# A change to a kernel

A Trainium2 kernel in Tile for eight cores. Each change is traced through the code before it is run; then its result is given, and at the end why.

## The inputs

From the reference program:

~~~python
kernel_name = 'mk_recurrent_d1_jaxref_r8_5aaa19'
_drawn_inputs = setup_float32
def setup_float32(seed: int=0):
    np.random.seed(seed)
    _w = jnp.asarray
    def _L0_attn_setup():
        import jax, jax.numpy as jnp
        import numpy as np
        KEY_DIM = 128
        SCALE = KEY_DIM ** (-0.5)
        key = jax.random.key(0)
        k1, k2, k3, k4 = jax.random.split(key, 4)
        B, S, E = (4, 256, 128)
        x = jax.random.normal(k1, (B, S, E), dtype=jnp.float32)
        WQ = jax.random.normal(k2, (KEY_DIM, E), dtype=jnp.float32) * E ** (-0.5)
        WK = jax.random.normal(k3, (KEY_DIM, E), dtype=jnp.float32) * E ** (-0.5)
        WV = jax.random.normal(k4, (KEY_DIM, E), dtype=jnp.float32) * E ** (-0.5)
        return {'x': x, 'WQ': WQ, 'WK': WK, 'WV': WV}
    _L0_attn_in = _L0_attn_setup()
    def _L0_ffn_setup():
        import jax, jax.numpy as jnp
        import numpy as np
        EPS = 1e-06
        N_EXPERTS = 8
        def _rms_norm(x, scale, eps=EPS):
            mean_sq = jnp.mean(x.astype(jnp.float32) ** 2, axis=-1, keepdims=True)
            s = scale.astype(jnp.float32) * jax.lax.rsqrt(mean_sq + eps)
            return x * s.astype(x.dtype)
        def _dist2(x, y):
            nx = jnp.sum(x ** 2, axis=-1)[..., :, None]
            ny = jnp.sum(y ** 2, axis=-1)[..., None, :]
            return nx + ny - 2.0 * (x @ y.T)
        key = jax.random.key(0)
        ks = jax.random.split(key, 5)
        dim, hidden, E = (128, 256, N_EXPERTS)
        x = jax.random.normal(ks[0], (4, 256, dim), dtype=jnp.float32)
        scale = jnp.ones((dim,), dtype=jnp.float32)
        centroids = jax.random.normal(ks[1], (E, dim), dtype=jnp.float32)
        up_w = jax.random.normal(ks[2], (E, dim, hidden * 2), dtype=jnp.float32) * dim ** (-0.5)
        down_w = jax.random.normal(ks[3], (E, hidden, dim), dtype=jnp.float32) * hidden ** (-0.5)
        return {'x': x, 'scale': scale, 'centroids': centroids, 'up_w': up_w, 'down_w': down_w}
    _L0_ffn_in = _L0_ffn_setup()
    _d = {'L0_attn_x': _L0_attn_in['x'], 'L0_attn_WQ': _L0_attn_in['WQ'], 'L0_attn_WK': _L0_attn_in['WK'], 'L0_attn_WV': _L0_attn_in['WV'], 'L0_ffn_scale': _L0_ffn_in['scale'], 'L0_ffn_centroids': _L0_ffn_in['centroids'], 'L0_ffn_up_w': _L0_ffn_in['up_w'], 'L0_ffn_down_w': _L0_ffn_in['down_w']}
    _x0 = _d['L0_attn_x']
    _d['L0_attn_x'] = jax.random.normal(jax.random.fold_in(jax.random.key(0), 1), (4, 512, 128), dtype=_x0.dtype)
    del _x0
    return _d
def setup_float32(seed=0):
    import zlib
    import numpy as np
    out = dict(_drawn_inputs(seed))
    spreads = {'L0_ffn_scale': (1.0, 0.2)}
    factors = {}
    for name, (base, spread) in spreads.items():
        noise = np.random.default_rng([zlib.crc32(name.encode()), seed]).standard_normal(out[name].shape)
        drawn = base * np.exp(spread * noise) if base else spread * noise
        out[name] = jnp.asarray(drawn.astype(out[name].dtype))
    for name, factor in factors.items():
        out[name] = (out[name] * factor).astype(out[name].dtype)
    return out
def setup_inputs():
    return {k: jnp.asarray(v).astype(jnp.bfloat16) for k, v in setup_float32(0).items()}
~~~

## The kernel

This version passes the check below.

~~~python
from contextlib import ExitStack
import concourse.bass as bass
import concourse.tile as tile
from concourse import mybir
from concourse.libnrt import PhysicalAddress
from concourse.replica_groups import get_dma_mask_from_physical
BF = mybir.dt.bfloat16
F32 = mybir.dt.float32
ALU = mybir.AluOpType
ACT = mybir.ActivationFunctionType
AX = mybir.AxisListType
NEG = -1.0e30
SCALE = 128.0 ** -0.5
def input_shard_spec():
    return {"L0_attn_x": (("core_a", "core_b"), None, None)}
def kernel(tc, ins, outs):
    nc = tc.nc
    x, out = ins["L0_attn_x"], outs[0]
    wq, wk, wv = ins["L0_attn_WQ"], ins["L0_attn_WK"], ins["L0_attn_WV"]
    scale, cent = ins["L0_ffn_scale"], ins["L0_ffn_centroids"]
    up, down = ins["L0_ffn_up_w"], ins["L0_ffn_down_w"]
    mm = nc.tensor.matmul
    dve, act, gp, pe = nc.vector, nc.scalar, nc.gpsimd, nc.tensor
    with ExitStack() as es:
        pool = es.enter_context(tc.sbuf_pool(name="sb", bufs=1))
        ps = es.enter_context(tc.psum_pool(name="ps", bufs=1))
        def sb(shape, dt, name):
            return pool.tile(shape, dt, name=name)
        def bank(tag, name, dt=F32):
            return ps.tile([128, 512 if dt == F32 else 1024], dt, name=name, tag=tag)
        def fl(ap):
            return ap.rearrange("p a b -> p (a b)")
        every = [sb([128, 8, 128], BF, f"every{i}") for i in range(2)]
        res = [sb([128, 128], BF, f"res{i}") for i in range(2)]
        with tc.manual_schedule():
            x_sb = sb([128, 4, 128], BF, "x_sb")
            cent_sb = sb([128, 128], BF, "cent_sb")
            sc_d = sb([128, 1], BF, "sc_d")
            wqk = sb([128, 2, 128], BF, "wqk")
            wv_sb = sb([128, 128], BF, "wv_sb")
            up_sb = sb([128, 8, 512], BF, "up_sb")
            dn_sb = sb([128, 8, 2, 128], BF, "dn_sb")
            one = sb([128, 128], BF, "one")
            dve.memset(one[:], 1.0)
            dve.memset(cent_sb[:], 0.0)
            nc.sync.dma_start(out=x_sb[:].rearrange("p (h q) e -> p h (q e)", q=2), in_=x.rearrange("b (h p q) e -> p (b h) (q e)", p=128, q=2))
            act.preload_act_table_set("natural_log_exp_and_others")
            act.dma_start(out=sc_d[:], in_=scale.rearrange("(d o) -> d o", o=1))
            nc.sync.dma_start(out=cent_sb[0:8, :], in_=cent[:, :])
            act.dma_start(out=wqk[:, 0, :], in_=wq[:, :])
            nc.sync.dma_start(out=wqk[:, 1, :], in_=wk[:, :])
            nc.sync.dma_start(out=wv_sb[:], in_=wv[:, :])
            nc.sync.dma_start(out=up_sb[:, 0:4], in_=up[0:4].rearrange("e d h -> d e h"))
            nc.sync.dma_start(out=up_sb[:, 4:8], in_=up[4:8].rearrange("e d h -> d e h"))
            nc.sync.dma_start(out=dn_sb[:], in_=down.rearrange("e (p k) d -> p e k d", k=2))
            zero = sb([128, 128], BF, "zero")
            dve.memset(zero[:], 0.0)
            mone = sb([128, 128], BF, "mone")
            dve.memset(mone[:], -1.0)
            hneg = sb([128, 128], BF, "hneg")
            dve.memset(hneg[:], -0.5)
            eps = sb([128, 1], F32, "eps")
            dve.memset(eps[:], 1e-11)
            mhalf = sb([128, 2], F32, "mhalf")
            dve.memset(mhalf[:], -0.5)
            vpar = dve.partition_id() % 2
            ident = sb([128, 128], BF, "ident")
            gp.affine_select(out=ident[:], in_=one[:], pattern=[[1, 128]], compare_op=ALU.is_equal, fill=0.0, base=0, channel_multiplier=-1)
            mS = sb([128, 3, 128], BF, "mS")
            for k, op in ((0, ALU.is_gt), (1, ALU.is_ge)):
                gp.affine_select(out=mS[:, k], in_=zero[:], pattern=[[-1, 128]], compare_op=op, fill=NEG, base=0, channel_multiplier=1)
            ident2 = sb([128, 128], BF, "ident2")
            gp.tensor_scalar(ident2[:], ident[:], 2.0, None, ALU.mult)
            scf = sb([128, 1], F32, "scf")
            gp.tensor_copy(scf[:], sc_d[:])
            own = lambda i: bass.ds(vpar + 2 * i, 1)
            xv = x_sb[:].rearrange("p (i q) d -> p i q d", q=2)
            fill_t = bank("P5", "fill")
            def warm(n, w=512):
                for _ in range(n):
                    mm(fill_t[:, 0:w].rearrange("p (a b) -> p a b", b=32), lhsT=one[:], rhs=one[:, 0:32].rearrange("p (a b) -> p a b", a=1).broadcast_to([128, w // 32, 32]), start=True, stop=True)
            warm(4)
            S = [bank(f"S{i}", f"S{i}") for i in range(2)]
            def prefill(i, q):
                c = 256 * i + 128 * q
                mm(S[i][:, c:c + 128], lhsT=ident[:], rhs=mS[:, 1 + q, :], start=(q == 0), stop=False, skip_group_check=True)
            dve.tensor_copy(mS[:, 2], mS[:, bass.ds(vpar, 1), :])
            for i in range(2):
                prefill(i, 0)
                prefill(i, 1)
            xl = sb([128, 4, 128], BF, "xl")
            st = sb([128, 4, 6], F32, "st")
            mv = sb([128, 4, 2], F32, "mv")
            chl = sb([128, 2, 8], BF, "chl")
            c2 = sb([128, 8], F32, "c2")
            sq = sb([128, 8], F32, "sq")
            shl = sb([128, 2, 8], BF, "shl")
            xoT = sb([128, 2, 128], BF, "xoT")
            lnv = sb([128, 2], F32, "lnv")
            rr = sb([128, 2], F32, "rr")
            nbx = sb([128, 2], F32, "nbx")
            ve = sb([128, 4], F32, "ve")
            rs = sb([128, 4], F32, "rs")
            nb = sb([128, 4], F32, "nb")
            w2 = sb([128, 2, 2, 8], F32, "w2")
            uw = sb([128, 2, 8], F32, "uw")
            lg = sb([128, 2, 8], F32, "lg")
            lmax = sb([128, 2, 1], F32, "lmax")
            oh = sb([128, 2, 8], BF, "oh")
            xr = sb([128, 2, 128], BF, "xr")
            xn = sb([128, 4, 128], BF, "xn")
            xrT = sb([128, 2, 128], BF, "xrT")
            xnT = sb([128, 4, 128], BF, "xnT")
            wvT = sb([128, 128], BF, "wvT")
            A = sb([128, 128], BF, "A")
            M = sb([128, 2, 4, 128], BF, "M")
            xre = sb([128, 2, 8, 128], BF, "xre")
            zT = sb([128, 256], BF, "zT")
            nm = sb([128, 2], F32, "nm")
            tiles = {"S0": S[0], "S1": S[1]}
            def pt(name, dt=F32):
                if name not in tiles:
                    tiles[name] = bank(tags[name], name, dt)
                return tiles[name]
            tg = sb([128, 2, 2, 128], F32, "tg")
            ug = sb([128, 2, 2, 128], F32, "ug")
            ac = sb([128, 2, 2, 128], BF, "ac")
            ae = sb([128, 2, 2, 8, 128], BF, "ae")
            gf = sb([128, 2, 128], BF, "gf")
            o_sb = sb([128, 2, 128], BF, "o_sb")
            rsum = sb([128, 2], F32, "rsum")
            rinv = sb([128, 2], F32, "rinv")
            pr = sb([128, 2, 4, 128], BF, "pr")
            pT = sb([128, 2, 4, 128], BF, "pT")
            uT = sb([128, 2, 128], BF, "uT")
            engines = {"A": act, "D": dve, "G": gp, "P": pe}
            def copy(eng, dst, src, scale=None):
                if eng is act:
                    act.activation(dst, src, ACT.Copy, scale=1.0 if scale is None else scale)
                elif scale is None:
                    eng.tensor_copy(dst, src)
                else:
                    eng.tensor_scalar(dst, src, scale, None, ALU.mult)
            def bn(e, j):
                dve.bn_stats(out=st[:, j], in_=x_sb[:, own(j), :] if j < 2 else xl[:, j])
            def agg(e, j):
                dve.bn_aggr(out=mv[:, j], in_=st[:, j])
            def take(e, h):
                dve.tensor_copy(xl[:, 2 * h:2 * h + 2].rearrange("p i (q d) -> p i q d", q=1), xv[:, :, bass.ds(vpar * -1 + 1 if h else vpar, 1), :])
            def var_eps(e, h):
                gp.tensor_scalar(ve[:, 2 * h:2 * h + 2], mv[:, 2 * h:2 * h + 2, 1], 1e-5, None, ALU.add)
            def var_pow(e, h):
                gp.tensor_tensor(rs[:, 2 * h:2 * h + 2], ve[:, 2 * h:2 * h + 2], mhalf[:], ALU.pow)
            def rms_ln(e):
                act.activation(lnv[:], mv[:, 0:2, 1], ACT.Ln, bias=eps[:], scale=1.0 + 1e-6)
            def rms_exp(e):
                act.activation(mv[:, 0:2, 1], lnv[:], ACT.Exp, scale=0.5)
            def rms_inv(e):
                if e is act:
                    act.activation(rr[:], lnv[:], ACT.Exp, scale=-0.5)
                else:
                    dve.reciprocal(rr[:], mv[:, 0:2, 1])
            def exp_table(e):
                act.preload_act_table_set("exp_and_others")
            def rms_bias(e):
                dve.scalar_tensor_tensor(nbx[:], mv[:, 0:2, 0], -1.0, rr[:], ALU.mult, ALU.mult)
            def norm_bias(e, h):
                dve.scalar_tensor_tensor(nb[:, 2 * h:2 * h + 2], mv[:, 2 * h:2 * h + 2, 0], -1.0, rs[:, 2 * h:2 * h + 2], ALU.mult, ALU.mult)
            def standardize(e, dst, j, r, b):
                if e is act:
                    act.activation(dst, xl[:, j], ACT.Identity, bias=b, scale=r)
                else:
                    e.tensor_scalar(dst, xl[:, j], mv[:, j, 0:1], r, ALU.subtract, ALU.mult)
            def rms(e, i):
                standardize(e, xr[:, i], i, rr[:, i:i + 1], nbx[:, i:i + 1])
            def norm(e, j):
                standardize(e, xn[:, j], j, rs[:, j:j + 1], nb[:, j:j + 1])
            first = set()
            def mm_part(tile, c, lhsT, rhs):
                mm(pt(tile)[:, c:c + 8], lhsT=lhsT, rhs=rhs, start=tile not in first, stop=True, skip_group_check=True)
                first.add(tile)
            def cent_t(e, k):
                pe.transpose(pt("p_c2" if k else "p_c", BF)[:, 0:8], cent_sb[:], ident[:, 0:8])
            def cent_hi(e):
                dve.tensor_tensor(chl[:, 0], pt("p_c")[:, 0:8], sc_d[:].broadcast_to([128, 8]), ALU.mult)
            def cent_full(e):
                dve.tensor_tensor(c2[:], pt("p_c")[:, 0:8], sc_d[:].broadcast_to([128, 8]), ALU.mult)
            def cent_lo(e):
                dve.tensor_tensor(chl[:, 1], c2[:], chl[:, 0], ALU.subtract)
            def sq_hi(e):
                act.activation(shl[:, 0], pt("p_c2")[:, 0:8], ACT.Square)
            def sq_full(e):
                act.activation(sq[:], pt("p_c2")[:, 0:8], ACT.Square)
            def sq_lo(e):
                e.tensor_tensor(shl[:, 1], sq[:], shl[:, 0], ALU.subtract)
            def sum_mm(e, k):
                mm_part("p_n", 0, mone[:], chl[:, k])
            def norm_mm(e, k):
                mm_part("p_n", 8, hneg[:], shl[:, k])
            def x_t(e, i):
                pe.transpose(pt("p_x", BF)[:, 128 * i:128 * i + 128], xl[:, i], ident[:])
            def x_tc(e):
                copy(e, fl(xoT[:]), pt("p_x")[:, 0:256])
            def logit_mm(e, k):
                for i in range(2):
                    mm_part("p_l", 8 * i, xoT[:, i], chl[:, k])
            def offsets(e):
                dve.tensor_tensor(w2[:], pt("p_n")[:, 0:16].rearrange("p (o s e) -> p o s e", o=1, s=2).broadcast_to([128, 2, 2, 8]), mv[:, 0:2].rearrange("p i (s o) -> p i s o", o=1).broadcast_to([128, 2, 2, 8]), ALU.mult)
            def offset(e):
                dve.tensor_tensor(uw[:], w2[:, :, 0], w2[:, :, 1], ALU.add)
            def logits(e):
                dve.tensor_tensor(lg[:], pt("p_l")[:, 0:16].rearrange("p (i e) -> p i e", i=2), uw[:], ALU.add)
            def gate_max(e):
                dve.tensor_reduce(lmax[:, :, 0], lg[:], AX.X, ALU.max)
            def one_hot(e):
                dve.tensor_tensor(oh[:], lg[:], lmax[:].broadcast_to([128, 2, 8]), ALU.is_ge)
            def norm_t(e, j):
                pe.transpose(pt("p_xo" if j < 2 else "p_xt", BF)[:, 128 * (j % 2):128 * (j % 2) + 128], xn[:, j], ident[:])
            def norm_tc(e, h):
                copy(e, xnT[:, h:4:2], pt("p_xt" if h else "p_xo")[:, 0:256].rearrange("p (j t) -> p j t", j=2))
            def rms_t(e, i):
                pe.transpose(pt("p_r", BF)[:, 128 * i:128 * i + 128], xr[:, i], ident[:])
            def rms_tc(e, i):
                copy(e, xrT[:, i], pt("p_r")[:, 128 * i:128 * i + 128], scf[:])
            def mask(e, i, e0):
                for x_ in range(e0, e0 + 4):
                    pe.transpose(pt(f"pm{i}", BF)[:, 128 * x_:128 * x_ + 128], oh[:, i, x_:x_ + 1].broadcast_to([128, 128]), ident[:])
            def mask_ps(i, e0, n):
                return pt(f"pm{i}")[:, 128 * e0:128 * (e0 + n)].rearrange("p (e t) -> p e t", e=n)
            def mask_c(e, i):
                copy(e, fl(M[:, i]), pt(f"pm{i}")[:, 512:1024])
            def masked_in(e, i, e0, n):
                dve.tensor_tensor(xre[:, i, e0:e0 + n], xrT[:, i:i + 1].broadcast_to([128, n, 128]), mask_ps(i, e0, n), ALU.mult)
            def up_proj(e, i, k, e0, n):
                h = pt(f"h{i}{k}")
                for x_ in range(e0, e0 + n):
                    for v in (1, 0):
                        mm(h[:, 128 * v:128 * v + 128], lhsT=up_sb[:, x_, 256 * v + k:256 * v + 256:2], rhs=xre[:, i, x_], start=(x_ == 0 and v == 1), stop=(x_ == 7), skip_group_check=True)
            def tanh_g(e, i, k):
                act.activation(tg[:, i, k], pt(f"h{i}{k}")[:, 128:256], ACT.Tanh, scale=0.5)
            def gate(e, i, k):
                dve.scalar_tensor_tensor(ug[:, i, k], tg[:, i, k], 1.0, pt(f"h{i}{k}")[:, 128:256], ALU.add, ALU.mult)
            def gated(e, i, k):
                dve.tensor_tensor(ac[:, i, k], ug[:, i, k], pt(f"h{i}{k}")[:, 0:128], ALU.mult)
            def masked_act(e, i, k, e0, n):
                e.tensor_tensor(ae[:, i, k, e0:e0 + n], ac[:, i, k:k + 1].broadcast_to([128, n, 128]), M[:, i, e0 - 4:e0 - 4 + n] if e0 >= 4 else mask_ps(i, e0, n), ALU.mult)
            def skip_add(e, i):
                mm(pt(f"py{i}")[:, 0:128], lhsT=ident2[:], rhs=xn[:, i], start=True, stop=False, skip_group_check=True)
            left = [16, 16]
            def down_proj(e, i, k, e0, n):
                for x_ in range(e0, e0 + n):
                    left[i] -= 1
                    mm(pt(f"py{i}")[:, 0:128], lhsT=ae[:, i, k, x_], rhs=dn_sb[:, x_, k], start=False, stop=(left[i] == 0), skip_group_check=True)
            def fill(e, w):
                warm(1, w)
            def qk(e):
                mm(pt("p_a")[:, 0:128], lhsT=wqk[:, 0], rhs=wqk[:, 1], start=True, stop=True)
            def qk_c(e):
                copy(e, A[:], pt("p_a")[:, 0:128])
            nk = (256, 512)
            def query(e):
                mm(pt("p_z")[:, 0:256].rearrange("p (i t) -> p i t", i=2), lhsT=A[:], rhs=xnT[:, 0:4:2], start=True, stop=True)
            def query_c(e):
                copy(e, zT[:], pt("p_z")[:, 0:256], SCALE)
            def scores(e, i):
                mm(S[i][:, 0:nk[i]], lhsT=zT[:, 128 * i:128 * i + 128], rhs=fl(xnT[:])[:, 0:nk[i]], start=False, stop=True, skip_group_check=True)
            def row_max(e, i):
                dve.tensor_reduce(nm[:, i:i + 1], S[i][:, 0:nk[i]], AX.X, ALU.max, negate=True)
            def softmax_exp(e, i):
                act.activation(fl(pr[:, i])[:, 0:nk[i]], S[i][:, 0:nk[i]], ACT.Exp, bias=nm[:, i:i + 1], accum_out=rsum[:, i:i + 1])
            def recip(e, i):
                dve.reciprocal(rinv[:, i:i + 1], rsum[:, i:i + 1])
            def prob_t(e, i):
                for j in range(2 * i + 2):
                    pe.transpose(pt(f"pp{i}", BF)[:, 128 * j:128 * j + 128], pr[:, i, j], ident[:])
            def prob_tc(e, i):
                copy(e, fl(pT[:, i])[:, 0:nk[i]], pt(f"pp{i}")[:, 0:nk[i]])
            def mix(e, i):
                for j in range(2 * i + 2):
                    mm(pt(f"pu{i}")[:, 0:128], lhsT=xn[:, (0, 2, 1, 3)[j]], rhs=pT[:, i, j], start=(j == 0), stop=(j == 2 * i + 1))
            def mix_c(e, i):
                copy(e, uT[:, i], pt(f"pu{i}")[:, 0:128])
            def value_t(e):
                pe.transpose(pt("p_wv", BF)[:, 0:128], wv_sb[:], ident[:])
            def value_tc(e):
                copy(e, wvT[:], pt("p_wv")[:, 0:128])
            def attend(e, i):
                mm(pt(f"po{i}")[:, 0:128], lhsT=uT[:, i], rhs=wvT[:], start=True, stop=True)
            def attend_c(e, i):
                copy(e, o_sb[:, i], pt(f"po{i}")[:, 0:128], rinv[:, i:i + 1])
            def silu(e, i):
                act.activation(gf[:, i], pt(f"py{i}")[:, 0:128], ACT.Silu, scale=0.5)
            def gate_out(e, i):
                dve.tensor_tensor(gf[:, i], gf[:, i], o_sb[:, i], ALU.mult)
            def add_x(e, i):
                dve.tensor_tensor(res[i][:], gf[:, i], xl[:, i], ALU.add)
            tags = dict(item.split(":") for item in """
                p_c2:P0 p_c:P1 p_x:P2 p_n:P3 p_a:P1 p_l:P0 p_wv:P3 p_r:P1 pm0:P5 p_xo:P0 pm1:P2 h00:P3 h01:P1 p_xt:P0 p_z:P4
                h10:P0 py0:P4 pp0:S0 h11:P1 pp1:P3 py1:S0 pu0:P0 pu1:P3 po0:P0 po1:P3
            """.split())
            order = """
                bn(1)D fill(224)P cent_t(1)P bn(0)D cent_t(0)P take(0)D sq_hi()A agg(1)D agg(0)D cent_hi()D sq_full()A
                cent_full()D take(1)D sq_lo()D cent_lo()D bn(2)D fill(224)P x_t(1)P var_eps(0)G rms_ln()A rms_exp()A x_t(0)P
                bn(3)D x_tc()A norm_mm(0)P var_pow(0)G sum_mm(0)P fill(256)P norm_mm(1)P sum_mm(1)P rms_inv()A rms(0)G qk()P
                qk_c()A offsets()D agg(2)D fill(288)P logit_mm(0)P offset()D rms(1)D exp_table()A logit_mm(1)P logits()D
                agg(3)D gate_max()D value_t()P value_tc()A var_eps(1)G var_pow(1)G one_hot()D fill(288)P rms_t(1)P fill(384)P
                rms_t(0)P norm(0)D norm(1)D rms_tc(0)D rms_tc(1)A mask(0,0)P mask(0,4)P masked_in(0,0,2)D norm(2)G norm_t(1)P
                norm_t(0)P mask(1,4)P mask(1,0)P up_proj(0,0,0,2)P masked_in(0,2,2)D up_proj(0,1,0,2)P norm(3)D norm_tc(0)A
                masked_in(0,4,4)D mask_c(0)D norm_t(3)P mask_c(1)A query()P up_proj(0,1,2,2)P masked_in(1,0,4)D
                masked_in(1,4,4)D query_c()A norm_t(2)P norm_tc(1)A up_proj(0,0,2,2)P up_proj(0,1,4,4)P scores(0)P
                tanh_g(0,1)A row_max(0)D up_proj(0,0,4,4)P tanh_g(0,0)A gate(0,1)D gated(0,1)D gate(0,0)D up_proj(1,0,0,4)P
                scores(1)P row_max(1)D skip_add(0)P softmax_exp(0)A masked_act(0,1,6,2)G recip(0)D up_proj(1,0,4,4)P
                prob_t(0)P up_proj(1,1,0,4)P up_proj(1,1,4,4)P tanh_g(1,0)A softmax_exp(1)A gated(0,0)D prob_tc(0)A
                masked_act(0,1,4,2)G gate(1,0)D masked_act(0,0,6,2)D gated(1,0)D prob_t(1)P masked_act(0,1,0,4)D
                masked_act(0,0,4,2)G down_proj(0,0,6,2)P skip_add(1)P tanh_g(1,1)A prob_tc(1)A recip(1)D masked_act(0,0,0,4)D
                mix(0)P down_proj(0,1,6,2)P down_proj(0,0,4,2)P gate(1,1)D masked_act(1,0,4,2)G down_proj(0,1,4,2)P mix_c(0)D
                gated(1,1)D silu_table()A masked_act(1,1,0,4)D masked_act(1,1,4,2)D down_proj(1,0,4,2)P mix(1)P attend(0)P
                down_proj(0,1,0,4)P masked_act(1,0,6,2)G down_proj(1,0,6,2)P down_proj(0,0,0,4)P down_proj(1,1,4,2)P
                masked_act(1,1,6,2)G mix_c(1)A down_proj(1,1,6,2)P down_proj(1,1,0,4)P silu(0)A attend_c(0)D attend(1)P
                attend_c(1)A masked_act(1,0,0,4)D gate_out(0)D down_proj(1,0,0,4)P silu(1)A add_x(0)D gate_out(1)D add_x(1)D
            """
            def silu_table(e):
                act.preload_act_table(ACT.Silu)
            steps = {f.__name__: f for f in (bn, agg, take, var_eps, var_pow, rms_ln, rms_exp, rms_inv, exp_table, rms_bias, norm_bias, standardize, rms, norm, cent_t, cent_hi, cent_full, cent_lo, sq_hi, sq_full, sq_lo, sum_mm, norm_mm, x_t, x_tc, logit_mm, offsets, offset, logits, gate_max, one_hot, norm_t, norm_tc, rms_t, rms_tc, mask, mask_c, masked_in, up_proj, tanh_g, gate, gated, masked_act, skip_add, down_proj, fill, qk, qk_c, query, query_c, scores, row_max, softmax_exp, recip, prob_t, prob_tc, mix, mix_c, value_t, value_tc, attend, attend_c, silu, gate_out, add_x, silu_table)}
            for item in order.split():
                name, rest = item.split("(")
                args, eng = rest.split(")")
                steps[name](engines[eng], *[int(a) for a in args.split(",") if a])
        ov = out.rearrange("b (i p q) e -> i p b (q e)", p=128, i=2)
        with tc.collective(replica_groups=[list(range(8))], shared_outs=[t[:] for t in every], sems=2) as cc:
            for arm in tc.SwitchCoreId([mybir.EngineType.Pool, mybir.EngineType.SP], n=128):
                lgc = arm.logical
                base = lgc - lgc % 8
                r = lgc % 8
                k = int(arm)
                chip = range(k - k % 8, k - k % 8 + 8)
                dst = [q for q in chip if PhysicalAddress.from_phys(q).to_logical() == base][0]
                pa = PhysicalAddress.from_phys(dst)
                mask = get_dma_mask_from_physical(k, dst)
                n = sum(bin(get_dma_mask_from_physical(q, dst)).count("1") for q in chip)
                for i in range(2):
                    cc.remote_dma(every[i][:, r, :], res[i][:], remote_sem=cc.sems[i], pid=pa.pnc, routing_id=pa.rid, dma_engine_mask=mask)
                if r == 0:
                    for i in range(2):
                        cc.wait_inc(cc.sems[i], n, acquire=[every[i][:]])
                        nc.sync.dma_start(out=ov[i], in_=every[i][:].rearrange("p (b q) e -> p b (q e)", b=4))
~~~

## The check

Each version is built for the chip and then run in the instruction-level simulator with its race detector on. The run must end, and the outputs must be finite and agree with the reference within bounds. A version can fail by a data race, a semaphore race, a deadlock, NaN or inf, wrong values, a read of memory that it has not written, or a refusal by the build. The simulator fills memory that was never written with NaN and refuses most reads of bytes that still belong to an earlier tile. Tile gives a tile its slot at its first write; tiles of one tag take their slots in the order in which the code first writes them, while other ready work may be reordered; a deadlock over slots is found when the kernel is built.

## Change 1, to the kernel above

~~~diff
--- before.py
+++ after.py
@@ -295,29 +295,29 @@
             def add_x(e, i):
                 dve.tensor_tensor(res[i][:], gf[:, i], xl[:, i], ALU.add)
             tags = dict(item.split(":") for item in """
-                p_c2:P0 p_c:P1 p_x:P2 p_n:P3 p_a:P1 p_l:P0 p_wv:P3 p_r:P1 pm0:P5 p_xo:P0 pm1:P2 h00:P3 h01:P1 p_xt:P0 p_z:P4
-                h10:P0 py0:P4 pp0:S0 h11:P1 pp1:P3 py1:S0 pu0:P0 pu1:P3 po0:P0 po1:P3
+                p_c2:P0 p_c:P1 p_x:P2 p_n:P3 p_a:P1 p_l:P0 p_xo:P3 p_wv:P0 py0:P2 p_r:P4 pm0:P1 pm1:P5 p_z:P3 h01:P0 h00:P4
+                p_xt:P3 h11:P3 pp0:S0 h10:P4 pu0:S0 pp1:S1 po0:P1 py1:S0 pu1:P4 po1:P2
             """.split())
             order = """
-                bn(1)D fill(224)P cent_t(1)P bn(0)D cent_t(0)P take(0)D sq_hi()A agg(1)D agg(0)D cent_hi()D sq_full()A
-                cent_full()D take(1)D sq_lo()D cent_lo()D bn(2)D fill(224)P x_t(1)P var_eps(0)G rms_ln()A rms_exp()A x_t(0)P
-                bn(3)D x_tc()A norm_mm(0)P var_pow(0)G sum_mm(0)P fill(256)P norm_mm(1)P sum_mm(1)P rms_inv()A rms(0)G qk()P
-                qk_c()A offsets()D agg(2)D fill(288)P logit_mm(0)P offset()D rms(1)D exp_table()A logit_mm(1)P logits()D
-                agg(3)D gate_max()D value_t()P value_tc()A var_eps(1)G var_pow(1)G one_hot()D fill(288)P rms_t(1)P fill(384)P
-                rms_t(0)P norm(0)D norm(1)D rms_tc(0)D rms_tc(1)A mask(0,0)P mask(0,4)P masked_in(0,0,2)D norm(2)G norm_t(1)P
-                norm_t(0)P mask(1,4)P mask(1,0)P up_proj(0,0,0,2)P masked_in(0,2,2)D up_proj(0,1,0,2)P norm(3)D norm_tc(0)A
-                masked_in(0,4,4)D mask_c(0)D norm_t(3)P mask_c(1)A query()P up_proj(0,1,2,2)P masked_in(1,0,4)D
-                masked_in(1,4,4)D query_c()A norm_t(2)P norm_tc(1)A up_proj(0,0,2,2)P up_proj(0,1,4,4)P scores(0)P
-                tanh_g(0,1)A row_max(0)D up_proj(0,0,4,4)P tanh_g(0,0)A gate(0,1)D gated(0,1)D gate(0,0)D up_proj(1,0,0,4)P
-                scores(1)P row_max(1)D skip_add(0)P softmax_exp(0)A masked_act(0,1,6,2)G recip(0)D up_proj(1,0,4,4)P
-                prob_t(0)P up_proj(1,1,0,4)P up_proj(1,1,4,4)P tanh_g(1,0)A softmax_exp(1)A gated(0,0)D prob_tc(0)A
-                masked_act(0,1,4,2)G gate(1,0)D masked_act(0,0,6,2)D gated(1,0)D prob_t(1)P masked_act(0,1,0,4)D
-                masked_act(0,0,4,2)G down_proj(0,0,6,2)P skip_add(1)P tanh_g(1,1)A prob_tc(1)A recip(1)D masked_act(0,0,0,4)D
-                mix(0)P down_proj(0,1,6,2)P down_proj(0,0,4,2)P gate(1,1)D masked_act(1,0,4,2)G down_proj(0,1,4,2)P mix_c(0)D
-                gated(1,1)D silu_table()A masked_act(1,1,0,4)D masked_act(1,1,4,2)D down_proj(1,0,4,2)P mix(1)P attend(0)P
-                down_proj(0,1,0,4)P masked_act(1,0,6,2)G down_proj(1,0,6,2)P down_proj(0,0,0,4)P down_proj(1,1,4,2)P
-                masked_act(1,1,6,2)G mix_c(1)A down_proj(1,1,6,2)P down_proj(1,1,0,4)P silu(0)A attend_c(0)D attend(1)P
-                attend_c(1)A masked_act(1,0,0,4)D gate_out(0)D down_proj(1,0,0,4)P silu(1)A add_x(0)D gate_out(1)D add_x(1)D
+                bn(0)D fill(224)P cent_t(1)P sq_full()A bn(1)D take(0)D cent_t(0)P sq_hi()A fill(224)P x_t(0)P agg(1)D x_t(1)P
+                agg(0)D norm_mm(0)P var_eps(0)G cent_full()D cent_hi()D rms_ln()A sum_mm(0)P var_pow(0)G rms_exp()A take(1)D
+                sq_lo()D fill(192)P norm_mm(1)P cent_lo()D sum_mm(1)P x_tc()A bn(3)D bn(2)D offsets()D agg(3)D qk()P offset()D
+                norm(0)D fill(288)P logit_mm(0)P rms_inv()A logit_mm(1)P logits()D fill(448)P norm_t(0)P agg(2)D gate_max()D
+                one_hot()D value_t()P skip_add(0)P norm(1)D rms(0)G rms_t(0)P qk_c()A mask(0,4)P rms(1)D rms_tc(0)D norm_t(1)P
+                exp_table()A mask(0,0)P var_eps(1)G var_pow(1)G norm(2)G norm_tc(0)D value_tc()A masked_in(0,0,2)D
+                masked_in(0,2,2)D mask(1,0)P masked_in(0,4,4)D rms_t(1)P mask(1,4)P norm(3)D rms_tc(1)A query()P
+                up_proj(0,1,0,2)P up_proj(0,1,2,2)P up_proj(0,0,0,2)P query_c()A norm_t(2)P norm_t(3)P up_proj(0,0,2,2)P
+                masked_in(1,0,4)D masked_in(1,4,4)D mask_c(0)A mask_c(1)D up_proj(0,0,4,4)P norm_tc(1)A scores(0)P row_max(0)D
+                tanh_g(0,0)A up_proj(0,1,4,4)P up_proj(1,1,0,4)P scores(1)P gate(0,0)D up_proj(1,1,4,4)P gated(0,0)D
+                tanh_g(0,1)A gate(0,1)D softmax_exp(0)A masked_act(0,0,4,2)G tanh_g(1,1)A prob_t(0)P masked_act(0,0,6,2)D
+                prob_tc(0)A up_proj(1,0,0,4)P up_proj(1,0,4,4)P mix(0)P gated(0,1)D masked_act(0,1,6,2)G row_max(1)D
+                gate(1,1)D down_proj(0,0,4,2)P softmax_exp(1)A masked_act(0,1,4,2)G tanh_g(1,0)A recip(0)D
+                masked_act(0,0,0,4)D down_proj(0,1,6,2)P prob_t(1)P gated(1,1)D masked_act(1,1,6,2)G mix_c(0)A
+                masked_act(0,1,0,4)D down_proj(0,0,6,2)P down_proj(0,1,4,2)P attend(0)P silu_table()A masked_act(1,1,4,2)D
+                skip_add(1)P down_proj(1,1,4,2)P gate(1,0)D attend_c(0)A prob_tc(1)D down_proj(0,0,0,4)P down_proj(1,1,6,2)P
+                gated(1,0)D down_proj(0,1,0,4)P masked_act(1,1,0,4)D masked_act(1,0,0,4)D recip(1)D mix(1)P
+                down_proj(1,1,0,4)P silu(0)A down_proj(1,0,0,4)P masked_act(1,0,4,2)D down_proj(1,0,4,2)P masked_act(1,0,6,2)G
+                gate_out(0)D down_proj(1,0,6,2)P silu(1)A mix_c(1)D attend(1)P add_x(0)D gate_out(1)D add_x(1)D
             """
             def silu_table(e):
                 act.preload_act_table(ACT.Silu)
~~~

### Trace

1. The diff has two hunks of text, both inside strings.
- Hunk a, `tags`: reassigns the PSUM tag of most tiles. Per tag the new members are P0: p_c2, p_l, p_wv, h01; P1: p_c, p_a, pm0, po0; P2: p_x, py0, po1; P3: p_n, p_xo, p_z, p_xt, h11; P4: p_r, h00, h10, pu1; P5: fill, pm1; S0: S0, pp0, pu0, py1; S1: S1, pp1.
- Hunk b, `order`: reorders every step and changes some engine letters. No shape or SBUF buffer changes.

2. Tag order. The pool has `bufs=1`, so each tag is a single bank; a new tile takes it after the last access of the previous tile. The schedule is manual, so each engine runs in written order. Any access to an old tile written after the new tile's first write may be a deadlock. First writes and last accesses follow, tag by tag.

3. P0. p_c2 is written by cent_t(1), read by sq_full()A and sq_hi()A, both early. p_l is first written at logit_mm(0), read by `logits()D`. p_wv is written at value_t, after logits; it is read by `value_tc()A`, after norm_tc(0). h01 is first written at up_proj(0,1,0,2), after value_tc. Closed: h01's readers are tanh_g(0,1), gate(0,1), gated(0,1), and nothing else follows on P0.

4. P1. p_c is written at cent_t(0), read by cent_full and cent_hi. p_a is written at qk, after cent_hi; read by `qk_c()A`, which stands before `mask(0,4)P`. pm0 is first written by mask(0,4). Its readers are masked_in(0,..), mask_c(0)A, and masked_act(0,k,e0<4) through `mask_ps`: masked_act(0,0,0,4)D and masked_act(0,1,0,4)D. po0 is written at attend(0), which stands after masked_act(0,1,0,4). Closed.

5. P2. p_x is written by x_t(0), x_t(1) and read by `x_tc()A`. py0 is first written by `skip_add(0)P`, after value_t and after x_tc. Its operand `xn[:, 0]` comes from norm(0)D, which now precedes it. py0 is read by silu(0)A. po1 is written by attend(1), after silu(0). Closed.

6. P3. p_n is written by norm_mm and sum_mm and read by `offsets()D`. p_xo is first written at norm_t(0), after offsets; norm_t(1) follows; norm_tc(0)D reads it. p_z is written by query()P after norm_tc(0); read by query_c()A. p_xt is written by norm_t(2), after query_c in the text; norm_tc(1)A reads it. h11 is first written at up_proj(1,1,0,4), after norm_tc(1). h11's readers are tanh_g(1,1), gate(1,1), gated(1,1). Closed.

7. P4. p_r is written by rms_t(0), read by rms_tc(0)D; rms_t(1) writes columns 128–255, read by `rms_tc(1)A`. h00 is first written at up_proj(0,0,0,2), after rms_tc(1). Readers are tanh_g(0,0), gate(0,0), gated(0,0)D, the last before up_proj(1,0,0,4). h10 then is read by tanh_g(1,0)A, gate(1,0)D, gated(1,0)D. pu1 is written by mix(1), after gated(1,0). Closed.

8. P5. The fill tile is written by warm; the last fill is `fill(448)P`, before norm_t(0). pm1 is written at mask(1,0), after it. pm1's reads are masked_in(1,..), mask_c(1)D, and masked_act(1,k,0,4). Nothing follows on P5, so closed.

9. S0 and S1. S0 is last read by `softmax_exp(0)A`; pp0 is written by prob_t(0) after it, read by `prob_tc(0)A`. pu0 is written by mix(0), after prob_tc(0); read by mix_c(0)A. py1 is written by skip_add(1), after mix_c(0). S1 is last read by softmax_exp(1)A; pp1 is written by prob_t(1) after it, read by prob_tc(1)D. Closed. The fact that pt creates tiles lazily, in order of use, matches these first writes.

10. Do readers find their operands written before, in program order? Router chain:
- `sq_full()A` before `sq_hi()A`; sq_lo()D after both. norm_mm(0) reads shl[:,0] after sq_hi; norm_mm(1) reads shl[:,1] after sq_lo. sum_mm(0) after cent_hi; sum_mm(1) after cent_lo, which has c2 from cent_full.
- agg(1), agg(0) follow bn(1), bn(0). var_eps(0)G stands after agg(0) and reads variance `mv[:, 0:2, 1]`, before `rms_exp()A` overwrites that column. rms_ln reads it as well, before rms_exp. Gp's read and act's write are across engines, but the tracker sees the access in program order. var_pow(0) reads ve and mhalf, not mv.
- x_t(0) reads xl after take(0). x_tc reads both halves of p_x after both transposes.

11. offsets reads p_n columns 0:16 and mv[:,0:2], where column 1 holds sqrt(var + ...) after rms_exp. Written order: rms_exp, norm_mm, sum_mm, then offsets. Formula holds: mean times −Σ(scale·c) plus std times −½Σc². logit_mm follows chl both halves and xoT. logits reads p_l and uw, after offset. gate_max, one_hot follow.

12. p_n has_written: mm_part sets `start=tile not in first`. The first p_n matmul is norm_mm(0) at column 8, which clears the bank's bits; sum_mm(0) at column 0 finds them clear and overwrites; norm_mm(1) and sum_mm(1) add. The Trainium skill's PSUM page gives that rule. The old code also began with norm_mm(0). p_l: logit_mm(0) i=0 starts, i=1 overwrites clear columns; k=1 adds.

13. Normalization. norm(0)D uses the tensor_scalar branch with `mv[:, j, 0:1]` and rs[:,0] from var_pow(0), written before. rms(0)G and rms(1)D need rr from rms_inv()A, which precedes; it reads lnv. These avoid nbx and nb, so the missing rms_bias and norm_bias matter only for act, and no norm or rms has A. norm(2)G follows var_pow(1)G; var_eps(1) follows agg(3), agg(2), which follow bn(3), bn(2) on xl[:,2:4] after take(1). norm(3)D after var_pow(1). Closed.

14. Transposes. norm_t(0) after norm(0); norm_t(1) after norm(1); norm_tc(0)D copies to `xnT[:, 0:4:2]` with no scale. rms_t(0) after rms(0)G; rms_t(1) after rms(1). rms_tc(0)D uses scf. mask(0,·) after one_hot. mask(0,4) writes columns 512–1023 of the BF tile, then mask(0,0); masked_in reads `mask_ps(i, e0, n)` for e 0–7, after both. masked_in(1,0,4), (1,4,4) follow rms_tc(1) and mask(1,0), mask(1,4).

15. Does a bf16 transpose into pm0 disturb the half read elsewhere? Both mask(0,4) and mask(0,0) precede masked_in(0,0,2), and the transposes write even runs of 128. p_r: rms_tc(0) reads columns 0–127 while rms_t(1) writes 128–255 in the same bank. Is that a bank collision? Tile tracks overlaps at bank level between engines on one tensor, so the pair is ordered.

16. Up projection. `start=(x_ == 0 and v == 1)`: each h tile starts at e0=0 v=1, v=0 overwrites clear columns. Expert order: h01: 0,1; 2,3; then 4–7. h00: 0,1; 2,3; 4–7. h11 and h10: 0–3, 4–7. Every tile gets eight experts before its tanh: tanh_g(0,0) after up_proj(0,0,4,4); tanh_g(0,1) after up_proj(0,1,4,4); tanh_g(1,1) after both h11; tanh_g(1,0)A after both h10. Good. xre for (0,2..7) is written by masked_in(0,2,2), (0,4,4) before use.

17. A circular wait on PE? scores(0)P reads zT (query_c) and xnT columns 0:256, indexes 0 and 1. Index 1 comes from norm_tc(1), with `h:4:2`, indexes 1 and 3; it precedes scores(0). norm_tc(1)A needs norm_t(2), norm_t(3), which precede. query needs xnT 0 and 2 by norm_tc(0). Closed.

18. row_max(0) precedes softmax_exp(0), row_max(1) precedes softmax_exp(1). scores(1) precedes row_max(1). recip(0)D follows softmax_exp(0). recip(1) follows softmax_exp(1). prob_t(0) j=0,1; prob_t(1) j=0..3. mix(0) reads pT via prob_tc(0) and xn; mix(1) after prob_tc(1)D. mix_c(0) and mix_c(1) precede attend(0), attend(1). wvT from value_tc(A), early.

19. The list ends `... mix_c(1)D attend(1)P add_x(0)D gate_out(1)D add_x(1)D`. gate_out(1) reads `o_sb[:, 1]`, written only by `attend_c(1)`. Is attend_c(1) in the new order? The old order has `attend_c(0)D attend(1)P attend_c(1)A`. In the new order only `attend_c(0)A` appears, after gate(1,0)D. The stretch from there runs prob_tc(1), down_proj, gated(1,0), masked_act, recip(1), mix(1), silu(0), gate_out(0), silu(1), mix_c(1), attend(1), add_x(0), gate_out(1), add_x(1): no attend_c(1). No other line writes o_sb[:, 1].

20. So gate_out(1)'s `dve.tensor_tensor(gf[:, i], gf[:, i], o_sb[:, i], ALU.mult)` for i=1 reads SBUF bytes never written under that tile. o_sb is a `[128, 2, 128]` tile, half written by attend_c(0). The simulator fills these with NaN. The tile itself has a slot, since o_sb[:, 0] is written earlier, so the build need not refuse. The question is whether the first failure is a never-written read or NaN: by the check's list a read of unwritten memory is its own failure, and NaN would follow from it.

21. Remaining: masked_act needs. (0,0) has 0–3, 4–5, 6–7; (0,1) likewise; (1,1): 6,2; 4,2; 0,4; (1,0): 0,4; 4,2; 6,2. Down_proj for i=0: (0,0) 4,2; 6,2; 0,4; (0,1) 6,2; 4,2; 0,4: sixteen. i=1: (1,1) 4,2; 6,2; 0,4; (1,0) 0,4; 4,2; 6,2: sixteen, each after its masked_act. GpSimd masked_act uses e0≥4 only, reading M in SBUF, written by mask_c. Closed. The tail collective is unchanged.

22. Ranking. Tags, bank reuse and accumulation all trace clean. One certain fault stands on every schedule: attend_c(1) is dropped, so gate_out(1) multiplies by half a tile never written, and the row block for i=1 would carry NaN into res[1]. A failure is forecast: a read of memory never written, with NaN as the other form the same fault could be reported in.

Verdict before the run: it reads memory that it has not written, or goes out of bounds (chance of passing: 3 in 100).

### Result

The version read memory that it had not written, or went out of bounds.

~~~text
concourse.bass_interp.WorkerFailure: Worker process crashed during simulation: 1 (exit code 1), 2 (exit code 1), 3 (exit code 1), 4 (exit code 1), 5 (exit code 1), 6 (exit code 1), 7 (exit code 1), 8 (exit code 1)
Worker 1 raised RuntimeError: Attempt to read data for sbuf tensor o_sb_197 (id: 59) accessed memory that's uninitialized
(The other workers' errors are in this exception's `raised`, and on stderr.)
~~~

## Trying a fix

Steps 19 and 20 found this fault: the message's `o_sb_197` (id 59), reported by worker 1, is `o_sb`, whose half 1 `gate_out(1)` reads. The repair must restore the dropped `attend_c(1)` between `attend(1)P` and `gate_out(1)D`; engine A is its engine in the passing order.

~~~diff
--- before.py
+++ after.py
@@ -318,5 +318,5 @@
                 gated(1,0)D down_proj(0,1,0,4)P masked_act(1,1,0,4)D masked_act(1,0,0,4)D recip(1)D mix(1)P
                 down_proj(1,1,0,4)P silu(0)A down_proj(1,0,0,4)P masked_act(1,0,4,2)D down_proj(1,0,4,2)P masked_act(1,0,6,2)G
-                gate_out(0)D down_proj(1,0,6,2)P silu(1)A mix_c(1)D attend(1)P add_x(0)D gate_out(1)D add_x(1)D
+                gate_out(0)D down_proj(1,0,6,2)P silu(1)A mix_c(1)D attend(1)P attend_c(1)A add_x(0)D gate_out(1)D add_x(1)D
             """
             def silu_table(e):
~~~

`attend_c(1)A` writes `o_sb[:, 1]` from `po1` with `rinv` from `recip(1)D`, all written earlier, so `gate_out(1)` finds both operands. `po1` takes P2 after `silu(0)A` has read `py0`, and the added copy follows `silu(1)A` on its engine, so no circular wait appears. Every other step of the old order is present in the new one. The remaining risk is a second fault among the many moved tags that the early stop hid. Chance of passing: 93 in 100.

The patched version passed the check.

The pass confirms that the missing `attend_c(1)` was the fault and that no second one stops this check; the patched version was not run on a chip. The patch cures the fault and gives up no part of the change. The forecast's "Every other step of the old order is present" is false: `fill(256)` and `fill(384)` are gone, one `fill(288)` of two remains, and `fill_t` is never read. No other place needs mending.

## Why change 1 failed

The check's own rule decides the case: bytes must be written before they are read. Before the change, `attend_c(1)A` stood ahead of `gate_out(1)D` in `order`.

The code settles the chip: `attend(1)` leaves its result in `po1` and no engine writes that half of `o_sb`, so `res[1]` would be built from leftover SBUF bytes, and half the output would be wrong (not run).

The trace in hindsight. Step 19 decided it by comparing the new order with the old one. Step 20 correctly gave the build no reason to refuse and put the unwritten read ahead of NaN, a doubt the message settles.

Step 1 is false in "two hunks": the diff prints one `@@` hunk with two changed blocks. Its "reorders every step" is false too: the second block also drops `attend_c(1)` and changes the fills. Step 11 is false in its written order: `norm_mm(0)` and `sum_mm(0)` stand before `rms_exp()A`, though all of them precede `offsets()D`, so its conclusion holds. The recounts of tags, of eight experts per `h` tile and of sixteen `down_proj` matmuls per `i` agree with the code.

The first run stopped at `o_sb` and could not confirm all of what the other steps closed. The patched version passed with the new tags and the rest of the new order in place, which bears out the conclusions that those steps drew for this check.

To carry over. When a schedule held as a list of named steps is reordered, check that every step of the old list with its arguments still appears, unless its result is no longer read, and that each writer precedes its reader. A tile with one half written still gets its slot, so the build need not refuse a missing writer of the other half, which here showed only at the read.
